# A change to a kernel

A Trainium2 kernel in raw Bass. Each change is traced through the code before it is run; then its result is given, and at the end why.

## The inputs

The reference program's inputs, by name, type and shape:

~~~text
x: float32 [12500, 16]
src: int32 [400000]
dst: int32 [400000]
edge_attr_8: float32 [400000, 8]
node_vec1: float32 [12500, 1]
L0_gnn_W1: float32 [16, 96]
L0_gnn_a_src1: float32 [3, 32]
L0_gnn_a_dst1: float32 [3, 32]
L0_gnn_b1: float32 [96]
L0_gnn_W2: float32 [96, 32]
L0_gnn_a_src2: float32 [1, 32]
L0_gnn_a_dst2: float32 [1, 32]
L0_gnn_b2: float32 [32]
L0_gnn_Wf: float32 [32, 16]
L0_gnn_bf: float32 [16]
L1_gnn_W1: float32 [16, 32]
L1_gnn_b1: float32 [32]
L1_gnn_gamma: float32 [32]
L1_gnn_beta: float32 [32]
L1_gnn_W2: float32 [32, 16]
L1_gnn_b2: float32 [16]
L2_gnn_W1: float32 [64, 32]
L2_gnn_b1: float32 [64]
L2_gnn_W2: float32 [16, 64]
L2_gnn_b2: float32 [16]
L3_gnn_W_msg_tp: float32 [16, 8, 16]
L3_gnn_W_msg_lin: float32 [16, 16]
L3_gnn_W_upd_tp: float32 [16, 16, 16]
L3_gnn_W_upd_lin: float32 [16, 16]
~~~

## The kernel

This version passes the check below. Parts that the changes do not touch are left out, as marked.

~~~python
import numpy as np
import concourse.bass as bass
from concourse import mybir
from contextlib import ExitStack
F32 = mybir.dt.float32
BF16 = mybir.dt.bfloat16
F16 = mybir.dt.float16
I32 = mybir.dt.int32
ALU = mybir.AluOpType
ACT = mybir.ActivationFunctionType
AX = mybir.AxisListType
P = 128
N, E = 12500, 400000
LANE = E // P
CH = 125
NCH = LANE // CH
PAIRS = NCH // 2
GRP = 5
NG = CH // GRP
DG = 4
DC = DG * GRP
SG = NG - DG
# ... lines 23 to 28 left out
D = 16
BE = 4
PC = 40
# ... lines 32 to 38 left out
HID = 64
# ... lines 40 to 75 left out
class Ctx:
    def __init__(self, nc, stack):
        self.nc, self.stack, self.count = nc, stack, 0
    def sb(self, name, shape, dt=F32):
        return self.stack.enter_context(self.nc.sbuf_tensor(name, shape, dt))[tuple(slice(None) for _ in shape)]
    def ps(self, name, shape, dt=F32):
        return self.stack.enter_context(self.nc.psum_tensor(name, shape, dt))[tuple(slice(None) for _ in shape)]
# ... lines 83 to 95 left out
def node_linear(k, name, src, w, out, K, M):
    groups = NT // GRP
    with ExitStack() as st:
# ... lines 99 to 101 left out
        pT = [c.ps(f"{name}_pT{b}", [K, 1024]) for b in range(2)]
        pO = [c.ps(f"{name}_pO{b}", [P, 512]) for b in range(2)]
        staged, transposed, copied, product, evacuated = (
            c.sem(name + s) for s in ("_staged", "_transposed", "_copied", "_product", "_evacuated"))
        with k.nc.Block() as block:
# ... lines 107 to 126 left out
            def _(a):
                def copy(n, b):
                    a.wait_ge(transposed, n + 1)
                    a.activation(tT[b][:, :], pT[b][:, 0:GRP * P], ACT.Copy).then_inc(copied, 1)
                with a.Fori(0, groups // 2) as j:
                    copy(2 * j, 0)
                    copy(2 * j + 1, 1)
            @block.tensor
            def _(pe):
                def transpose(n, b):
                    pe.wait_ge(staged, n + 1)
                    pe.nop(nofuse=True)
                    for g in range(GRP):
                        mm = pe.transpose(pT[b][:, g * P:(g + 1) * P], stage[b][:, g, :], k.ident[:, :])
                    mm.then_inc(transposed, 1)
                def multiply(n, b, first=False):
                    pe.wait_ge(copied, n + 1)
                    if not first:
                        pe.wait_ge(evacuated, n - 1)
                    for g in range(GRP):
                        mm = pe.matmul(pO[b][:, g * M:(g + 1) * M], tT[b][:, g * P:(g + 1) * P], w,
                                       start=True, stop=True)
                    mm.then_inc(product, 1)
# ... lines 150 to 187 left out
def selu(k, name, x, tmp, bias):
    with ExitStack() as st:
# ... lines 190 to 192 left out
        with k.nc.Block() as block:
            @block.vector
            def _(v):
                ch = Chain(v, step)
                ch(v.tensor_tensor(x[:, :, :], x[:, :, :], bc(bias, shape, 1), ALU.add))
# ... lines 198 to 207 left out
def store_nodes(k, name, parts, table):
    with ExitStack() as st:
        c = Ctx(k.nc, st)
        stored = c.sem(name + "_stored")
        with k.nc.Block() as block:
            @block.sync
            def _(s):
                at = 0
                view = table[0:NP, :].rearrange("(t p) f -> p t f", p=P)
                for part in parts:
                    w = part.shape[2]
                    s.dma_start(view[:, :, at:at + w], part).then_inc(stored, 16)
                    at += w
                s.wait_ge(stored, 16 * len(parts))
def vector_block(k, name, body):
    with ExitStack() as st:
        step = Ctx(k.nc, st).sem(name + "_step")
        with k.nc.Block() as block:
            @block.vector
            def _(v):
                body(v, Chain(v, step))
# ... lines 229 to 275 left out
def mend_tables(k, name, order, first_id):
    tab = k.dram(name + "_tab", [NP, 3])
    with ExitStack() as st:
        c = Ctx(k.nc, st)
        node = c.sb(name + "_node", [P, NT, 3])
        row = c.sb(name + "_row", [P, 3])
# ... lines 282 to 287 left out
        vector_block(k, name + "f", fields)
# ... lines 289 to 386 left out
def setup(k, x, src, dst):
    c = k
    with ExitStack() as st:
# ... lines 390 to 396 left out
        with k.nc.Block() as block:
# ... lines 398 to 418 left out
            def _(v):
# ... lines 420 to 426 left out
                ch(v.tensor_scalar(c.ident[:, :], c.iota[:, :], c.part[:, 0:1], None, ALU.is_equal))
                ch(v.tensor_scalar(c.before[:, :], c.iota[:, :], c.part[:, 0:1], None, ALU.is_gt))
                ch(v.memset(c.ones[:, :], 1.0))
                ch(v.tensor_copy(c.ident_b[:, :], c.ident[:, :]))
                ch(v.tensor_scalar(c.ident128_b[:, :], c.ident[:, :], float(P), None, ALU.mult))
# ... lines 432 to 442 left out
SPREAD_PIECE = 4250
SPREAD_PIECES = (E + NP) * SPREAD_F // (P * SPREAD_PIECE) + 1
SPREAD_SIZE = SPREAD_PIECES * P * SPREAD_PIECE
def digits(k, name, src_i, lo, hi):
    with ExitStack() as st:
# ... lines 448 to 453 left out
        vector_block(k, name, body)
def order_tables(k, name, counts, order, lane_edges):
    with ExitStack() as st:
        c = Ctx(k.nc, st)
        pt = c.ps(name + "_pt", [P, 512])
# ... lines 459 to 524 left out
def scan_chunk(v, ch, data, keep, carry, F, op=ALU.mult, op1=ALU.add, at=0):
    for f in range(F):
        ch.loose(v.tensor_tensor_scan(data[:, :, at + f], keep, data[:, :, at + f], carry[:, f:f + 1], op, op1))
    ch.wait()
    ch(v.tensor_copy(carry[:, 0:F], data[:, CH - 1, at:at + F]))
def histogram_steps():
    size = 4 * GRP
    steps = [(at, min(size, DC - at), True) for at in range(0, DC, size)] + [(at, min(size, CH - at), False) for at in range(DC, CH, size)]
    return steps, max(n for _, n, _ in steps)
def histograms(k, c, name):
# ... lines 535 to 538 left out
    oh_lo = [[c.sb(f"{name}_oh_lo{o}{b}", [P, most, P], BF16) for b in range(2)] for o in range(2)]
    oh_hi = [[c.sb(f"{name}_oh_hi{o}{b}", [P, most, NT], BF16) for b in range(2)] for o in range(2)]
    acc = [c.ps(f"{name}_acc{o}", [P, 512]) for o in range(3)]
    iota = c.ps(name + "_iota", [P, P])
# ... lines 543 to 545 left out
    def scalar(a):
        a.wait_ge(zero_made, 1)
        flat = k.spread_buf[:].rearrange("(r p f) -> r p f", p=P, f=SPREAD_PIECE)
        for r in range(SPREAD_PIECES):
            a.dma_start(flat[r], zeros[:, :]).then_inc(zeroed, 16)
        a.wait_ge(zeroed, 16 * SPREAD_PIECES)
    def vector_first(v):
        v.memset(zeros[:, :], 0.0).then_inc(zero_made, 1)
        v.memset(oh_lo[0][0][:, 0:2, :], 0.0).then_inc(cleared, 1)
        v.tensor_copy(iota[:, :], k.iota[:, :]).then_inc(cleared, 1)
        v.wait_ge(cleared, 2)
    def vector(v, ch, i, q, b, landed):
        start, n, _ = steps[q]
        v.wait_ge(used, i * len(steps) + q + 1)
        for first in range(0, n, GRP):
            m = min(GRP, n - first)
            part = slice(first, first + m)
            at = bass.ds(i * CH + start + first, m)
            landed(start + first + 1)
            for o, (lo, hi) in enumerate(digits_of):
                v.tensor_tensor(oh_lo[o][b][:, part, :], bc(lo[:, at], [P, m, P], 2),
                                bc(iota[:, :], [P, m, P], 1), ALU.is_equal).then_inc(ready, 1)
                v.tensor_tensor(oh_hi[o][b][:, part, :], bc(hi[:, at], [P, m, NT], 2),
# ... lines 569 to 573 left out
    def tensor_first(pe):
        pe.wait_ge(cleared, 1)
        for o in range(3):
            mm = pe.matmul(acc[o][:, 0:NT], oh_lo[0][0][:, 0, :], oh_lo[0][0][:, 1, 0:NT], start=True, stop=True,
                           skip_group_check=True)
        mm.then_inc(used, 2)
    def tensor(pe, i, q, b):
        start, n, direct = steps[q]
        pe.wait_ge(ready, i * made[-1] + made[q])
        for o in range(2):
            for g in range(n):
                mm = pe.matmul(acc[2 if o and direct else o][:, 0:NT], oh_lo[o][b][:, g, :], oh_hi[o][b][:, g, :],
                               start=False, stop=True, skip_group_check=True)
        mm.then_inc(used, 1)
# ... lines 588 to 610 left out
def gat_gather(k, name, table, F, heads, edges, maxes, carry, side):
    FX = F - heads
    with ExitStack() as st:
# ... lines 614 to 624 left out
        with k.nc.Block() as block:
# ... lines 626 to 630 left out
            def _(v):
# ... lines 632 to 634 left out
                def chunk(i, b, j):
                    side.vector_chunk(v, ch, i, b, lambda n: v.wait_ge(begun, i * NG + n // GRP + 1))
# ... lines 637 to 832 left out
def count_in_group(k, c, name):
    per = 3
    steps = -(-SG // per)
    pB = [c.ps(f"{name}_pB{b}", [P, 2048]) for b in range(2)]
# ... lines 837 to 856 left out
    def tensor(pe, i, q, b):
        pe.wait_ge(used, i * steps + q + 1)
        for e in range(len(groups(q)) * GRP):
            at = bass.ds(i * CH + DC + q * per * GRP + e, 1)
            pe.matmul(pB[b][:, e * P:(e + 1) * P], k.src_lo[:, at].to_broadcast([P, P]), k.ident_b[:, :],
                      start=True, stop=False)
            mm = pe.matmul(pB[b][:, e * P:(e + 1) * P], k.src_hi[:, at].to_broadcast([P, P]), k.ident128_b[:, :],
                           start=False, stop=True)
        mm.then_inc(rowed, 1)
    return LongSteps(vector, tensor, steps, steps + SG * (GRP + 1), tensor_first=lambda pe: pe.sem_inc(used, 2))
def count_before_group(k, c, name, q0, groups, table_in):
    pB = c.ps(name + "_pB", [P, 1024])
    pT = c.ps(name + "_pT", [P, 512])
    pR = c.ps(name + "_pR", [P, 512])
    iota = c.ps(name + "_iota", [P, P])
    table = k.free_place
    oh_lo = c.sb(name + "_oh_lo", [P, GRP, P], BF16)
# ... lines 874 to 877 left out
    rowed, hot, hotT, looked, added, copied, ranked, laid = (
# ... lines 879 to 882 left out
    def vector(v, ch, i, q):
        n = i * groups + (q - q0)
        at = bass.ds(i * CH + q * GRP, GRP)
        v.wait_ge(added, n + 1)
        v.tensor_tensor(oh_lo[:, :, :], bc(k.src_lo[:, at], [P, GRP, P], 2), bc(iota[:, :], [P, GRP, P], 1),
                        ALU.is_equal).then_inc(hot, 1)
        ch(v.tensor_tensor(oh_hi[:, :, :], bc(k.src_hi[:, at], [P, GRP, NT], 2),
# ... lines 890 to 897 left out
        v.tensor_tensor(k.rank[:, at], r5[:, :], k.rank[:, at], ALU.add).then_inc(ranked, 1)
        v.wait_ge(ranked, n + 1)
    def tensor_first(pe):
        pe.matmul(pT[:, 0:NT], k.ident[:, :], table_in[:, :], start=True, stop=True,
                  skip_group_check=True).then_inc(added, 1)
    def tensor_rows(pe, i, q):
        for g in range(GRP):
            at = bass.ds(i * CH + q * GRP + g, 1)
            mm = pe.matmul(pB[:, g * P:(g + 1) * P], k.src_lo[:, at].to_broadcast([P, P]), k.ident_b[:, :],
                           start=True, stop=True)
        mm.then_inc(rowed, 1)
    def tensor(pe, i, q, direct):
        n = i * groups + (q - q0)
        pe.wait_ge(hotT, n + 1)
        pe.wait_ge(copied, n + 1)
        for g in range(GRP):
            mm = pe.matmul(pR[:, g * NT:(g + 1) * NT], loT[:, g, :], table[:, :], start=True, stop=True)
        mm.then_inc(looked, 1)
        for g in range(GRP):
            mm = pe.matmul(pT[:, 0:NT], oh_lo[:, g, :], oh_hi[:, g, :], start=False, stop=True,
                           skip_group_check=True)
        mm.then_inc(added, 1)
    def scalar(a):
        with a.Fori(0, NCH * groups + 1) as n:
            a.wait_ge(added, n + 1)
            a.activation(table[:, :], pT[:, 0:NT], ACT.Copy).then_inc(copied, 1)
# ... lines 924 to 926 left out
def scatter_column_loop(g, i, j, b, view, M, stage, staged, ready, sent, parts=1):
    g.wait_ge(staged[b], (j + 1) * 16)
    for t in range(SC):
        if parts == 1 and t == 0 or parts > 1 and t % GRP == 0:
            g.wait_ge(ready, i + 1 if parts == 1 else i * NG + (DG + t // GRP + 1))
# ... lines 932 to 944 left out
def match_rows(k, name):
    with ExitStack() as st:
        c = Ctx(k.nc, st)
        src_f = c.sb(name + "_src_f", [P, NCH, PC])
        turned = c.ps(name + "_turned", [PC, NCH * P])
        node = c.sb(name + "_node", [PC, NCH * P], I32)
        part = c.sb(name + "_part", [PC, NCH * P], I32)
        both = c.sb(name + "_both", [PC, 2, NCH * P], F16)
        staged, transposed, step, stored = (c.sem(name + s) for s in ("_staged", "_transposed", "_step", "_stored"))
        with k.nc.Block() as block:
            @block.tensor
            def _(pe):
                pe.wait_ge(staged, 1)
                for i in range(NCH):
                    mm = pe.transpose(turned[:, i * P:(i + 1) * P], src_f[:, i, :], k.ident[:, :])
                mm.then_inc(transposed, 1)
            @block.vector
            def _(v):
# ... lines 963 to 968 left out
                ch(v.tensor_copy(both[:, 1, :], part[:, :]))
                ch(v.tensor_scalar(part[:, :], node[:, :], 10, 7, ALU.logical_shift_right, ALU.logical_shift_left))
                ch(v.tensor_scalar(node[:, :], node[:, :], P - 1, None, ALU.bitwise_and))
                ch(v.tensor_tensor(both[:, 0, :], node[:, :], part[:, :], ALU.add))
            @block.sync
            def _(s):
                s.wait_ge(step, 6)
                for h in range(2):
                    s.dma_start(k.match[h].rearrange("i (c l) -> c i l", l=P),
                                both[:, h, :].rearrange("c (i l) -> c i l", l=P)).then_inc(stored, 16)
                s.wait_ge(stored, 32)
class Match:
    def __init__(self, k, c, name, left):
# ... lines 982 to 984 left out
        self.row = c.sb(name + "_row", [P, 2, PC * P], F16)
# ... lines 986 to 991 left out
        self.acc = [c.ps(f"{name}_acc{b}", [P, 512]) for b in range(2)]
        self.out = c.ps(name + "_out", [P, 512])
# ... lines 994 to 996 left out
    def vector_first(self, v, ch, values):
        k = self.k
        ch(v.tensor_scalar(self.first[:, :], k.iota[:, 0:MJ], float(P), k.part[:, 0:1], ALU.mult, ALU.add))
        grid = k.ident[:, :].rearrange("p (r f) -> p r f", f=D)
# ... lines 1001 to 1017 left out
    def load(self, s, i, m):
        at = slice(m * BE * P, (m + 1) * BE * P)
        for h in range(2):
            s.dma_start(self.row[:, h, at],
                        self.k.match[h][bass.ds(i, 1), at].to_broadcast([P, BE * P])).then_inc(self.rows_in[m], 16)
# ... lines 1023 to 1031 left out
    def multiply(self, pe, i, m):
# ... lines 1033 to 1035 left out
        for j in range(MJ):
            for part in range(PARTS):
                mm = pe.matmul(self.acc[m % 2][:, :],
# ... lines 1039 to 1041 left out
        mm.then_inc(self.multiplied, 1)
# ... lines 1043 to 1049 left out
    def collapse(self, pe, i, m):
# ... lines 1051 to 1053 left out
        at = (m % 2) * 256
        for e in range(BE):
            mm = pe.matmul(self.out[:, at + e * D:at + (e + 1) * D], self.kept[m % 2][:, e * P:(e + 1) * P],
                           self.fold[:, :], start=True, stop=True)
        mm.then_inc(self.folded, 1)
    def empty(self, v, G, i, m):
        n = i * NB + m
        v.wait_ge(self.folded, n + 3)
        at = (m % 2) * 256
        v.tensor_copy(G[:, PCH + m * BE:PCH + (m + 1) * BE, :],
                      self.out[:, at:at + BE * D].rearrange("p (e f) -> p e f", f=D)).then_inc(self.emptied, 1)
class DirectSums:
    BANKS = 4
    def __init__(self, c, name, wide, near=None):
        self.wide, self.near = wide, near
        self.oh_lo = [c.sb(f"{name}_ohl{b}", [P, P]) for b in range(2)]
# ... lines 1070 to 1073 left out
        self.acc = c.ps(name + "_acc", [P, self.BANKS, 512])
# ... lines 1075 to 1077 left out
    def vector_first(self, v, k):
# ... lines 1079 to 1083 left out
        for b in range(2):
            v.memset(self.wide[b][:, :, :], 0.0).then_inc(self.hot, 1)
            v.memset(self.oh_lo[b][:, :], 0.0).then_inc(self.hot, 1)
# ... lines 1087 to 1091 left out
    def products(self, pe, b, start):
        for q in range(self.BANKS):
            mm = pe.matmul(self.acc[:, q, 0:self.w * D], self.oh_lo[b][:, :],
                           self.wide[b][:, q * self.w:(q + 1) * self.w, :].rearrange("p t d -> p (t d)"),
                           start=start, stop=True, skip_group_check=True)
        mm.then_inc(self.added, 1)
    def vector(self, v, k, M, i, d, b):
        m = i * DC + d
        at = bass.ds(i * CH + d, 1)
        v.wait_ge(self.added, m + 1)
        v.tensor_tensor(self.oh_lo[b][:, :], self.iota, k.src_lo[:, at].to_broadcast([P, P]),
                        ALU.is_equal).then_inc(self.made, 1)
        v.tensor_tensor(self.oh_hi[b], self.iota[:, 0:NT], k.src_hi[:, at].to_broadcast([P, NT]),
                        ALU.is_equal).then_inc(self.hot, 1)
        v.wait_ge(self.hot, m + 5)
        v.tensor_tensor(self.wide[b][:, :, :], bc(self.oh_hi[b], [P, NT, D], 2),
                        M[:, bass.ds(d, 1), 0:D].to_broadcast([P, NT, D]), ALU.mult).then_inc(self.made, 1)
    def tensor(self, pe, i, d, b):
        pe.wait_ge(self.made, (i * DC + d) * 2 + 2)
        self.products(pe, b, False)
    def vector_last(self, v, out):
        v.wait_ge(self.added, NCH * DC + 2)
        for q in range(self.BANKS):
            v.tensor_copy(out[:, q * self.w:(q + 1) * self.w, :],
                          self.acc[:, q, 0:self.w * D].rearrange("p (t d) -> p t d", d=D)).then_inc(self.out_sem, 1)
def release_messages(g, b, j, sent, mfree):
    g.wait_ge(sent[b], (j + 1) * (16 * SC))
    g.nop(nofuse=True).then_inc(mfree[b], 1)
def sheaf_edges(k, name, table, scans, messages, first, carry, w1, b1, w2, b2, direct, wide):
    F = D + 1
    with ExitStack() as st:
        c = Ctx(k.nc, st)
        G = [c.sb(f"{name}_G{b}", [P, CH, F]) for b in range(2)]
        X = [c.sb(f"{name}_X{b}", [P, CH, F]) for b in range(2)]
        M = [c.sb(f"{name}_M{b}", [P, CH, F]) for b in range(2)]
        O = c.sb(name + "_O", [P, CH, D])
        stage = [c.sb(f"{name}_stage{b}", [P, CH], I32) for b in range(2)]
        rstage = [c.sb(f"{name}_rstage{b}", [P, SC], I32) for b in range(2)]
        V = c.sb(name + "_V", [P, CH, 2, D])
        T = c.sb(name + "_T", [P, CH, 2, D])
        dots = c.sb(name + "_dots", [P, CH, 4])
        sq = c.sb(name + "_sq", [P, GRP, 4, D])
# ... lines 1134 to 1145 stand in the diff
        free = [c.sem(f"{name}_free{b}") for b in range(2)]
        sent = [c.pool_dma_sem(f"{name}_sent{b}") for b in range(2)]
        mfree = [c.sem(f"{name}_mfree{b}") for b in range(2)]
        loaded = [c.sem(f"{name}_loaded{b}") for b in range(2)]
        stored = c.sem(name + "_stored")
# ... lines 1151 to 1157 stand in the diff
                def gather(i, b, j):
                    gather_column_loop(g, i, j, b, table, G, stage, staged, free, 1, got)
                def scatter(i, b, j):
                    scatter_column_loop(g, i, j, b, messages, M, rstage, rstaged, messaged, sent)
                for b in range(2):
                    g.sem_inc(mfree[b], 1)
                gather(0, 0, 0)
                with g.Fori(0, PAIRS - 1) as j:
                    gather(2 * j + 1, 1, j)
                    scatter(2 * j, 0, j)
                    gather(2 * j + 2, 0, j + 1)
                    release_messages(g, 0, j, sent, mfree)
                    scatter(2 * j + 1, 1, j)
                    release_messages(g, 1, j, sent, mfree)
                gather(NCH - 2, 1, PAIRS - 1)
                scatter(NCH - 3, 0, PAIRS - 1)
                gather(NCH - 1, 0, PAIRS)
                release_messages(g, 0, PAIRS - 1, sent, mfree)
                scatter(NCH - 2, 1, PAIRS - 1)
                release_messages(g, 1, PAIRS - 1, sent, mfree)
                scatter(NCH - 1, 0, PAIRS)
                g.wait_ge(sent[0], 16 * SC * (PAIRS + 1))
            @block.vector
            def _(v):
                for b in range(2):
                    v.sem_inc(free[b], 1)
                ch = Chain(v, step)
                ch(v.memset(carry[:, 0:D], 0.0))
                sums.vector_first(v, k)
                def take_off(out, y, n, part):
                    ch(v.tensor_tensor(T[:, :, 1, :], V[:, :, n, :], bc(part, [P, CH, D], 2), ALU.mult))
                    ch(v.tensor_tensor(out, y, T[:, :, 1, :], ALU.subtract))
                def reflect(out, y, n):
                    tmp = T[:, :, 1, :]
                    ch(v.tensor_tensor(tmp, y, V[:, :, n, :], ALU.mult))
                    ch(v.tensor_reduce(dot[:, :], tmp, axis=AX.X, op=ALU.add))
                    ch(v.tensor_tensor(dot[:, :], dot[:, :], dots[:, :, n], ALU.mult))
                    take_off(out, y, n, dot[:, :])
                def chunk(i, b, j, direct_before):
# ... lines 1197 to 1202 left out
                    def pair_group(q):
                        at = bass.ds(q * GRP, GRP)
                        ch(v.tensor_copy(pair[:, :, 0, :], G[b][:, at, 0:D]))
                        v.tensor_copy(pair[:, :, 1, :], X[b][:, at, 0:D]).then_inc(paired, 1)
                    def evacuate(q):
                        v.wait_ge(vectored, i * NG + q + 1)
                        v.tensor_tensor(V[:, bass.ds(q * GRP, GRP), :, :].rearrange("p c n d -> p c (n d)"),
                                        pV[:, 0:GRP * 2 * D].rearrange("p (c n) -> p c n", c=GRP),
                                        bc(b2[:, :], [P, GRP, 2 * D], 1), ALU.add).then_inc(evacuated, 1)
                    def group_dots(q):
                        at = bass.ds(q * GRP, GRP)
                        ch.loose(v.tensor_tensor(sq[:, :, 0:2, :], V[:, at, :, :], V[:, at, :, :], ALU.mult))
                        ch.loose(v.tensor_tensor(sq[:, :, 2, :], V[:, at, 0, :], G[b][:, at, 0:D], ALU.mult))
                        ch(v.tensor_tensor(sq[:, :, 3, :], V[:, at, 1, :], X[b][:, at, 0:D], ALU.mult))
                        ch(v.tensor_reduce(dots[:, at, :], sq[:, :, :, :], axis=AX.X, op=ALU.add))
                    def spread_column(d, half):
                        if direct_before:
                            sums.vector(v, k, M[1 - b], i - 1, d, half)
                    def group_step(q, half=None):
                        v.wait_ge(transposed, i * NG + q + 1)
                        pair_group(q + 1)
                        v.wait_ge(evacuated, i * NG + q)
# ... lines 1225 to 1229 left out
                    v.wait_ge(transposed, i * NG + 1)
# ... lines 1231 to 1239 left out
                    with v.Fori(DC, NG - 1) as q:
                        ch.enter(q - DC, 5)
                        group_step(q)
                        ch.leave(NG - 1 - DC, 5)
                    v.wait_ge(evacuated, i * NG + (NG - 1))
                    group_dots(NG - 2)
                    evacuate(NG - 1)
                    v.wait_ge(evacuated, (i + 1) * NG)
                    group_dots(NG - 1)
# ... lines 1249 to 1251 left out
                    ch(v.tensor_scalar(lengths, lengths, 2.0, None, ALU.mult))
                    ch(v.tensor_tensor(dots[:, :, 2:4], dots[:, :, 2:4], lengths, ALU.mult))
                    if direct_before:
                        v.wait_ge(sums.made, i * (2 * DC))
                    A = T[:, :, 0, :]
                    v.wait_ge(mfree[b], j + 1)
                    take_off(A, X[b][:, :, 0:D], 1, dots[:, :, 3])
                    reflect(A, A, 0)
                    ch(v.tensor_tensor(M[b][:, :, 0:D], A, bc(X[b][:, :, D], [P, CH, D], 2), ALU.mult))
                    v.tensor_copy(M[b][:, :, D], k.src_i[:, cols(i)]).then_inc(messaged, 1)
                    v.wait_ge(stored, (i + 1) * 16)
                    take_off(A, G[b][:, :, 0:D], 0, dots[:, :, 2])
                    reflect(A, A, 1)
                    v.tensor_tensor(O[:, :, :], A, bc(G[b][:, :, D], [P, CH, D], 2),
                                    ALU.mult).then_inc(free[b], 1)
                    v.wait_ge(free[b], j + 2)
                    for f in range(D):
                        ch.loose(v.tensor_tensor_scan(O[:, :, f], keep, O[:, :, f], carry[:, f:f + 1],
                                                      ALU.mult, ALU.add))
                    ch.wait()
                    v.tensor_copy(carry[:, 0:D], O[:, CH - 1, :]).then_inc(scanned, 1)
                    v.wait_ge(scanned, i + 1)
                per = 2 + F + 1 + 5 * NG + 4 + 2 * (2 + 5) + 1 + D
                chunk(0, 0, 0, False)
                with v.Fori(0, PAIRS) as j:
                    ch.enter(j, 2 * per)
                    chunk(2 * j + 1, 1, j, True)
                    chunk(2 * j + 2, 0, j + 1, True)
                    ch.leave(PAIRS, 2 * per)
                v.nop(nofuse=True)
                with v.Fori(0, DC // 2) as m:
                    sums.vector(v, k, M[0], NCH - 1, 2 * m, 0)
                    sums.vector(v, k, M[0], NCH - 1, 2 * m + 1, 1)
                sums.vector_last(v, direct)
            @block.tensor
            def _(pe):
                def chunk(i, direct_before):
# ... lines 1289 to 1316 stand in the diff
                    with pe.Fori(0, DC // 2) as m:
                        for half in range(2):
# ... lines 1319 to 1328 stand in the diff
                    chunk(2 * j + 2, True)
                with pe.Fori(0, DC // 2) as m:
                    sums.tensor(pe, NCH - 1, 2 * m, 0)
                    sums.tensor(pe, NCH - 1, 2 * m + 1, 1)
            @block.scalar
# ... lines 1334 to 1344 stand in the diff
                        relu(i * NG + q)
                        copy(i * NG + q + 1)
                    relu(i * NG + (NG - 1))
                over_chunks(a, chunk)
            @block.sync
            def _(s):
                s.sem_inc(stored, 16)
                def load(i, b):
                    load_indices(s, k.src_lanes, stage, staged, i, b)
                    s.dma_start(X[b][:, :, :], rows(table_view(k, F, E))[:, cols(i), :]).then_inc(loaded[b], 16)
                def load_ranks(i, b, j):
                    s.wait_ge(mfree[b], j + 1)
                    load_indices(s, k.rank_lanes, rstage, rstaged, i, b, DC, SC)
                def chunk(i, b, more, ranks=None):
                    s.wait_ge(scanned, i + 1)
                    s.dma_start(rows(scans)[:, cols(i), :], O[:, :, :]).then_inc(stored, 16)
                    if more:
                        load(i + 2, b)
                    if ranks:
                        load_ranks(*ranks)
                load(0, 0)
                load(1, 1)
                load_ranks(0, 0, 0)
                load_ranks(1, 1, 0)
                chunk(0, 0, True)
                with s.Fori(0, PAIRS - 1) as j:
                    chunk(2 * j + 1, 1, True, (2 * j + 2, 0, j + 1))
                    chunk(2 * j + 2, 0, True, (2 * j + 3, 1, j + 1))
                chunk(NCH - 2, 1, False, (NCH - 1, 0, PAIRS))
                chunk(NCH - 1, 0, False)
                s.wait_ge(stored, 16 * (NCH + 1))
def src_order_scan(k, name, messages, scans, carry, F, find_keep):
    with ExitStack() as st:
        c = Ctx(k.nc, st)
        G = [c.sb(f"{name}_G{b}", [P, SC, F]) for b in range(2)]
        O = [c.sb(f"{name}_O{b}", [P, SC, D]) for b in range(2)]
        prev = c.sb(name + "_prev", [P, 1])
# ... lines 1382 to 1441 left out
def product_edges(k, name, attr, messages, first, w, direct, wide):
    with ExitStack() as st:
# ... lines 1444 to 1446 left out
        M = [c.sb(f"{name}_M{b}", [P, CH, D]) for b in range(2)]
# ... lines 1448 to 1451 left out
        pT = c.ps(name + "_pT", [P, 1024])
        pM = c.ps(name + "_pM", [P, 512])
        sums = DirectSums(c, name + "d", wide, c.ps(name + "_near", [P, 512])[:, :])
# ... lines 1455 to 1458 left out
        dfree, used, step, outered, transposed, copied, product, silued = (
# ... lines 1460 to 1462 left out
        with k.nc.Block() as block:
            @block.gpsimd
            def _(g):
                for b in range(2):
                    g.sem_inc(mfree[b], 1)
                def scatter(i, b, j):
                    scatter_column_loop(g, i, j, b, messages, M, rstage, rstaged, silued, sent, NG)
# ... lines 1470 to 1477 left out
            def _(v):
                ch = Chain(v, step)
                ch(v.memset(begin[:, :], 0.0))
                def chunk(i, b, j):
# ... lines 1482 to 1486 left out
                    def outer_products(q):
                        at = bass.ds(q * GRP, GRP)
                        v.wait_ge(transposed, i * NG + q + 1)
                        v.tensor_tensor(outer[:, :, :, :], bc(X[b][:, at, :], [P, GRP, D, DE], 3),
                                        bc(A[b][:, at, :], [P, GRP, D, DE], 2), ALU.mult).then_inc(outered, 1)
# ... lines 1492 to 1494 left out
                    v.wait_ge(silued, i * NG + DG)
                    v.nop(nofuse=True)
                    with v.Fori(0, DC // 2) as m:
                        outer_products(2 * m + (DG + 1))
                        sums.vector(v, k, M[b], i, 2 * m, 0)
                        outer_products(2 * m + (DG + 2))
                        sums.vector(v, k, M[b], i, 2 * m + 1, 1)
                    v.wait_ge(sums.made, (i + 1) * (2 * DC))
                    v.wait_ge(outered, (i + 1) * NG)
# ... lines 1504 to 1506 left out
                sums.vector_first(v, k)
                over_chunks(v, chunk, ch, 2 + D + 1)
                sums.vector_last(v, direct)
            @block.tensor
            def _(pe):
                pe.sem_inc(transposed, 1)
                def transpose(n):
                    pe.wait_ge(outered, n + 1)
                    for g in range(GRP):
                        mm = pe.transpose(pT[:, g * P:(g + 1) * P],
                                          outer[:, g, :, :].rearrange("p i j -> p (i j)"), k.ident[:, :])
                    mm.then_inc(transposed, 1)
                def multiply(n):
                    pe.wait_ge(copied, n + 1)
                    for g in range(GRP):
                        mm = pe.matmul(pM[:, g * D:(g + 1) * D], outT[:, g * P:(g + 1) * P], w[:, :],
                                       start=True, stop=True)
                    mm.then_inc(product, 1)
                def chunk(i, b, j):
                    with pe.Fori(0, DG + 1) as q:
                        transpose(i * NG + q)
                        multiply(i * NG + q)
                    with pe.Fori(0, DC // 2) as m:
                        for half in range(2):
                            n = i * NG + 2 * m + (DG + 1 + half)
                            transpose(n)
                            sums.tensor(pe, i, 2 * m + half, half)
                            multiply(n)
                sums.tensor_first(pe)
                over_chunks(pe, chunk)
            @block.scalar
            def _(a):
                def chunk(i, b, j):
# ... lines 1540 to 1542 left out
                    with a.Fori(0, NG) as q:
                        n = i * NG + q
                        a.wait_ge(transposed, n + 2)
                        a.activation(outT[:, :], pT[:, 0:GRP * P], ACT.Copy).then_inc(copied, 1)
# ... lines 1547 to 1573 left out
def program(nc, x, src, dst, attr, w, out):
    with ExitStack() as st:
# ... lines 1576 to 1578 left out
        k.ident = k.sb("ident", [P, P])
        k.iota = k.sb("iota", [P, P])
        k.part = k.sb("part", [P, 1])
        k.before = k.sb("before", [P, P])
# ... lines 1583 to 1585 left out
        k.earlier = k.sb("earlier", [P, GRP * P])
# ... lines 1587 to 1634 left out
def load_small(k, name, copies):
    with ExitStack() as st:
        loaded = Ctx(k.nc, st).sem(name + "_loaded")
        with k.nc.Block() as block:
            @block.sync
            def _(s):
                with k.nc.allow_non_contiguous_dma("small weights"):
                    for dst, src in copies:
                        s.dma_start(dst, src).then_inc(loaded, 16)
                s.wait_ge(loaded, 16 * len(copies))
def row_bc(ap, n=P):
    return ap.rearrange("(a f) -> a f", a=1).to_broadcast([n, ap.shape[0]])
def gat1(k, w, dst, carry, first, y):
# ... lines 1648 to 1653 left out
    with ExitStack() as st:
        c = Ctx(nc, st)
        w1 = c.sb("g1_w1", [D, H1 * C1])
# ... lines 1657 to 1659 left out
        b1 = c.sb("g1_b1", [P, H1 * C1])
        w2 = c.sb("g1_w2", [H1 * C1, C2 + 2])
# ... lines 1662 to 1666 left out
        vector_block(k, "g1z", lambda v, ch: ch(v.memset(w1d[:, :], 0.0)))
        load_small(k, "g1l", [
            (w1[:, :], w["L0_gnn_W1"]),
            (a1[:, 0, :], row_bc(w["L0_gnn_a_src1"].rearrange("h c -> (h c)"), D)),
            (a1[:, 1, :], row_bc(w["L0_gnn_a_dst1"].rearrange("h c -> (h c)"), D)),
            (b1[:, :], row_bc(w["L0_gnn_b1"])),
            (w2[:, 0:C2], w["L0_gnn_W2"]),
# ... lines 1674 to 1676 left out
        def fold(v, ch):
            for s in range(2):
                ch(v.tensor_tensor(a1[:, s, :], a1[:, s, :], w1[:, :], ALU.mult))
                ch(v.tensor_reduce(wa[:, s, :], a1[:, s, :].rearrange("p (h c) -> p h c", h=H1), axis=AX.X,
                                   op=ALU.add))
                ch(v.tensor_tensor(t2[:, s, :], a2[:, s, :], w2[:, 0:C2], ALU.mult))
                ch(v.tensor_reduce(w2[:, C2 + s:C2 + s + 1], t2[:, s, :], axis=AX.X, op=ALU.add))
        vector_block(k, "g1f", fold)
        node_linear(k, "g1a", k.x, wa[:, :, :].rearrange("p s h -> p (s h)"), al, D, 2 * H1)
        store_nodes(k, "g1t", [k.x[:, :, :], al[:, :, 0:H1]], tab)
        with ExitStack() as s1:
            c1 = Ctx(nc, s1)
            k.dst_lo, k.dst_hi = (c1.sb(n, [P, LANE], BF16) for n in ("dst_lo", "dst_hi"))
            with ExitStack() as s0:
                dst_i = Ctx(nc, s0).sb("dst_again", [P, LANE], I32)
                load_small(k, "dl", [(dst_i[:, :], dst.rearrange("(p c) -> p c", p=P))])
# ... lines 1693 to 1701 left out
        with ExitStack() as s3:
# ... lines 1703 to 1709 left out
            with ExitStack() as s4:
                tmp = Ctx(nc, s4).sb("g1_tmp", [P, NT, H1 * C1])
                selu(k, "g1s", h1, tmp, b1[:, :])
            node_linear(k, "g1c2", h1, w2[:, :], h2, H1 * C1, C2 + 2)
# ... lines 1714 to 1738 left out
def gat_normalise(k, name, agg, x, pself, heads, FX, c):
# ... lines 1740 to 1751 left out
    vector_block(k, name, body)
def gat2(k, w, carry, first, y):
# ... lines 1754 to 1758 left out
    with ExitStack() as st:
        c = Ctx(nc, st)
        b2 = c.sb("g2_b2", [P, C2])
# ... lines 1762 to 1765 left out
        load_small(k, "g2l", [(b2[:, :], row_bc(w["L0_gnn_b2"])), (wf[:, :], w["L0_gnn_Wf"]),
# ... lines 1767 to 1772 left out
        with ExitStack() as s3:
# ... lines 1774 to 1778 left out
            with ExitStack() as s4:
                tmp = Ctx(nc, s4).sb("g2_tmp", [P, NT, C2])
                selu(k, "g2s", agg[:, :, 0:C2], tmp, b2[:, :])
# ... lines 1782 to 1785 left out
        vector_block(k, "g2r", residual)
# ... lines 1787 to 1802 left out
def gcn(k, w, carry, y, scan16, tab16, tab16b):
    nc = k.nc
    HG = 32
    with ExitStack() as st:
        c = Ctx(nc, st)
        k.free_place = c.sb("c_free_place", [P, NT])
        w1, w2 = c.sb("c_w1", [D, HG]), c.sb("c_w2", [HG, D])
        b1, gamma, beta = (c.sb(n, [P, HG]) for n in ("c_b1", "c_gamma", "c_beta"))
        b2 = c.sb("c_b2", [P, D])
# ... lines 1812 to 1814 left out
        load_small(k, "cl", [(w1[:, :], w["L1_gnn_W1"]), (w2[:, :], w["L1_gnn_W2"]),
                             (b1[:, :], row_bc(w["L1_gnn_b1"])), (gamma[:, :], row_bc(w["L1_gnn_gamma"])),
                             (beta[:, :], row_bc(w["L1_gnn_beta"])), (b2[:, :], row_bc(w["L1_gnn_b2"]))])
        vector_block(k, "cd", lambda v, ch: ch(v.tensor_scalar(
            dinv[:, :], k.by_dst["count"][:, :], 1.0, None, ALU.add)))
        root_inverse(k, "cr", dinv[:, :], dinv[:, :], 1.0)
        def aggregate(name, values, table, side):
            vector_block(k, name + "a", lambda v, ch: ch(v.tensor_tensor(
# ... lines 1823 to 1830 left out
            vector_block(k, name + "f", finish)
# ... lines 1832 to 1834 left out
        with ExitStack() as s2:
            h = Ctx(nc, s2).sb("c_h", [P, NT, HG])
            node_linear(k, "ch", agg, w1[:, :], h, D, HG)
            batch_norm_relu(k, "cn", h, b1, gamma, beta, HG)
            node_linear(k, "co", h, w2[:, :], y, HG, D)
        aggregate("c2", y[:, :, :], tab16b, lambda k, c, n: count_before_group(
            k, c, n, DG + half, SG - half, k.free_place))
        def residual(v, ch):
            ch(v.tensor_tensor(y[:, :, :], agg[:, :, :], bc(b2[:, :], [P, NT, D], 1), ALU.add))
            ch(v.tensor_tensor(y[:, :, :], y[:, :, :], k.x[:, :, :], ALU.add))
        vector_block(k, "cs", residual)
        layer_norm(k, "cy", y, k.x)
def batch_norm_relu(k, name, h, b1, gamma, beta, HG):
    with ExitStack() as st:
# ... lines 1849 to 1853 left out
        pS = c.ps(name + "_pS", [P, 512])
        step, ready, summed, rooted = (c.sem(name + s) for s in ("_step", "_ready", "_summed", "_rooted"))
        shape = [P, NT, HG]
        with k.nc.Block() as block:
            @block.tensor
            def _(pe):
                for n in range(2):
                    pe.wait_ge(ready, n + 1)
                    pe.matmul(pS[:, n * HG:(n + 1) * HG], k.ones[:, :], part[:, :],
                              start=True, stop=True).then_inc(summed, 1)
            @block.scalar
            def _(a):
                a.wait_ge(ready, 3)
                a.activation(var[:, :], var[:, :], ACT.Sqrt).then_inc(rooted, 1)
            @block.vector
            def _(v):
                ch = Chain(v, step)
                ch(v.tensor_tensor(h[:, :, :], h[:, :, :], bc(b1[:, :], shape, 1), ALU.add))
                ch(v.tensor_tensor(t[:, :, :], h[:, :, :], bc(k.node_mask[:, :], shape, 2), ALU.mult))
                v.tensor_reduce(part[:, :], t[:, :, :].rearrange("p t f -> p f t"), axis=AX.X,
                                op=ALU.add).then_inc(ready, 1)
                v.wait_ge(summed, 1)
                ch(v.tensor_scalar(mean[:, :], pS[:, 0:HG], 1.0 / N, None, ALU.mult))
                ch(v.tensor_tensor(h[:, :, :], h[:, :, :], bc(mean[:, :], shape, 1), ALU.subtract))
                ch(v.tensor_tensor(t[:, :, :], h[:, :, :], h[:, :, :], ALU.mult))
                ch(v.tensor_tensor(t[:, :, :], t[:, :, :], bc(k.node_mask[:, :], shape, 2), ALU.mult))
                v.tensor_reduce(part[:, :], t[:, :, :].rearrange("p t f -> p f t"), axis=AX.X,
                                op=ALU.add).then_inc(ready, 1)
                v.wait_ge(summed, 2)
                v.tensor_scalar(var[:, :], pS[:, HG:2 * HG], 1.0 / N, 1e-5, ALU.mult, ALU.add).then_inc(ready, 1)
                v.wait_ge(rooted, 1)
                ch(v.reciprocal(var[:, :], var[:, :]))
                ch(v.tensor_tensor(var[:, :], var[:, :], gamma[:, :], ALU.mult))
                ch(v.tensor_tensor(h[:, :, :], h[:, :, :], bc(var[:, :], shape, 1), ALU.mult))
                ch(v.tensor_tensor(h[:, :, :], h[:, :, :], bc(beta[:, :], shape, 1), ALU.add))
                ch(v.tensor_scalar(h[:, :, :], h[:, :, :], 0.0, None, ALU.max))
def sheaf(k, w, carry, first, y, scan16, messages):
    nc = k.nc
# ... lines 1892 to 1910 stand in the diff
            (w2[HID:2 * HID, 1, :], W2.rearrange("o h -> h o")),
            (b2[:, 0:D], row_bc(w["L2_gnn_b2"])), (b2[:, D:2 * D], row_bc(w["L2_gnn_b2"]))])
        def degrees(v, ch):
            ch(v.tensor_copy(xd[:, :, 0:D], k.x[:, :, :]))
            ch(v.tensor_tensor(xd[:, :, D], k.by_dst["count"][:, :], k.by_src["count"][:, :], ALU.add))
            ch(v.tensor_tensor(xd[:, :, D], xd[:, :, D], k.src_direct[:, :], ALU.add))
        vector_block(k, "sd", degrees)
        root_inverse(k, "sr", xd[:, :, D], xd[:, :, D], 1e-5)
# ... lines 1919 to 1925 stand in the diff
        first_src = c.sb("s_first_src", [P, 1], I32)
        first_src_f = c.sb("s_first_src_f", [P, 1])
        load_small(k, "sf", [(first_src_f[:, :], rows(messages, LS)[:, 0, D:D + 1])])
        vector_block(k, "si", lambda v, ch: ch(v.tensor_copy(first_src[:, :], first_src_f[:, :])))
        mend_tables(k, "sm", k.by_src, first_src)
        src_order_scan(k, "ss", messages, scan16, carry, D + 1, True)
        lane_carries(k, "sq", carry[:, 0:D], D, k.by_src, ALU.add, scan16)
        extract(k, "sw", scan16, k.by_src, y, D, ALU.add)
        def residual(v, ch):
            ch(v.tensor_tensor(y[:, :, :], y[:, :, :], agg[:, :, :], ALU.add))
            ch(v.tensor_tensor(y[:, :, :], y[:, :, :], direct[:, :, :], ALU.add))
            ch(v.tensor_tensor(y[:, :, :], y[:, :, :], bc(xd[:, :, D], [P, NT, D], 2), ALU.mult))
            ch(v.tensor_tensor(y[:, :, :], y[:, :, :], k.x[:, :, :], ALU.add))
            ch(v.tensor_scalar(y[:, :, :], y[:, :, :], 0.0, None, ALU.max))
            ch(v.tensor_tensor(y[:, :, :], y[:, :, :], k.x[:, :, :], ALU.add))
        vector_block(k, "sv", residual)
        layer_norm(k, "sy", y, k.x)
def product(k, w, carry, first, y, scan16, messages, attr):
    nc = k.nc
    tab = k.dram("tab6", [NP, D])
    norm_lin = 1.0 / float(np.float32(np.sqrt(D)))
    norm_upd = 1.0 / float(np.float32(np.sqrt(D * D)))
    with ExitStack() as st:
        c = Ctx(nc, st)
        wm = c.sb("p_wm", [P, D])
        wl = c.sb("p_wl", [D, D])
        wu = c.sb("p_wu", [P, 2, D])
        wo = c.sb("p_wo", [D, D])
        agg = c.sb("p_agg", [P, NT, D])
        direct = c.sb("p_direct", [P, NT, D])
        load_small(k, "pl", [
            (wm[:, :], w["L3_gnn_W_msg_tp"].rearrange("i j h -> (i j) h")), (wl[:, :], w["L3_gnn_W_msg_lin"]),
            (wu[:, 0, :], w["L3_gnn_W_upd_tp"][0:D // 2].rearrange("i j h -> (i j) h")),
            (wu[:, 1, :], w["L3_gnn_W_upd_tp"][D // 2:D].rearrange("i j h -> (i j) h")),
            (wo[:, :], w["L3_gnn_W_upd_lin"])])
        store_nodes(k, "pt", [k.x[:, :, :]], tab)
        spread(k, "pp", k.x, D, tab, first[:, 0:D])
        product_edges(k, "pe", attr, messages, first, wm, direct, (y, agg))
        src_order_scan(k, "ps", messages, scan16, carry, D, False)
        lane_carries(k, "pc", carry[:, 0:D], D, k.by_src, ALU.add, scan16)
        extract(k, "px", scan16, k.by_src, y, D, ALU.add)
        vector_block(k, "pj", lambda v, ch: ch(v.tensor_tensor(y[:, :, :], y[:, :, :], direct[:, :, :], ALU.add)))
        node_linear(k, "pn", y, wl[:, :], agg, D, D)
        vector_block(k, "pq", lambda v, ch: ch(v.tensor_scalar(
            agg[:, :, :], agg[:, :, :], norm_lin, None, ALU.mult)))
        u = c.sb("p_u", [P, NT, D])
        for half in range(2):
            with ExitStack() as s3:
# ... lines 1974 to 1978 left out
                vector_block(k, f"po{half}", outer)
# ... lines 1980 to 1997 left out
        vector_block(k, "pr", residual)
# ... lines 1999 to 2019 left out
~~~

## The check

Each version is built for the chip and then run in the instruction-level simulator with its race detector on. The run must end, and the outputs must be finite and agree with the reference within bounds. A version can fail by a data race, a semaphore race, a deadlock, NaN or inf, wrong values, a read of memory that it has not written, or a refusal by the build. The simulator fills memory that was never written with NaN and refuses most reads of bytes that still belong to an earlier tile.

## Change 1, to the kernel above

~~~diff
--- before.py
+++ after.py
@@ -1134,12 +1134,12 @@
         dot = c.sb(name + "_dot", [P, CH])
         begin = c.sb(name + "_begin", [P, CH])
         pair = c.sb(name + "_pair", [P, GRP, 2, D])
-        pairT = c.sb(name + "_pairT", [2 * D, 2, GRP * P // 2])
-        hid = c.sb(name + "_hid", [P, 2, GRP * P // 2])
-        both = c.ps(name + "_pTV", [P, 1024])
-        pT, pV = both[0:2 * D, 0:GRP * P], both[:, GRP * P:GRP * P + GRP * 2 * D]
-        pH = c.ps(name + "_pH", [P, 2, 512])
-        sums = DirectSums(c, name + "d", wide)
+        pairT = c.sb(name + "_pairT", [P, 2, P])
+        hid = c.sb(name + "_hid", [P, GRP * P])
+        mid = c.ps(name + "_pHT", [P, 1024])
+        pH, pT = mid[:, 0:GRP * P], mid[:, GRP * P:GRP * P + 2 * P]
+        pV = c.ps(name + "_pV", [P, GRP * 2 * D])
+        sums = DirectSums(c, name + "d", wide, c.ps(name + "_near", [P, 512])[:, :])
         staged = [c.sem(f"{name}_staged{b}") for b in range(2)]
         rstaged = [c.sem(f"{name}_rstaged{b}") for b in range(2)]
         got = [c.pool_dma_sem(f"{name}_got{b}") for b in range(2)]
@@ -1151,7 +1151,7 @@
         messaged, scanned, step, paired, transposed, copied, hidden, relued, vectored, evacuated = (
             c.sem(name + s) for s in ("_messaged", "_scanned", "_step", "_paired", "_transposed", "_copied",
                                       "_hidden", "_relued", "_vectored", "_evacuated"))
-        HALF = GRP * P // 2
+        STACK = P // (2 * D)
         with k.nc.Block() as block:
             @block.gpsimd
             def _(g):
@@ -1289,28 +1289,27 @@
                     def transpose(n):
                         pe.wait_ge(paired, n + 1)
                         pe.nop(nofuse=True)
+                        pe.transpose(pT[:, 0:P], pair[:, 0:STACK, :, :].rearrange("p g n d -> p (g n d)"),
+                                     k.ident[:, :])
+                        pe.transpose(pT[0:2 * D, P:2 * P], pair[:, STACK, :, :].rearrange("p n d -> p (n d)"),
+                                     k.ident[:, :]).then_inc(transposed, 1)
+                    def hidden_layer(n):
                         for g in range(GRP):
-                            mm = pe.transpose(pT[:, g * P:(g + 1) * P],
-                                              pair[:, g, :, :].rearrange("p n d -> p (n d)"), k.ident[:, :])
-                        mm.then_inc(transposed, 1)
-                    def hidden_layer(n):
-                        pe.wait_ge(copied, n + 1)
-                        for h in range(2):
-                            mm = pe.matmul(pH[:, h, 0:HALF], w1[:, :], pairT[:, h, :], start=True, stop=True)
+                            mm = pe.matmul(pH[:, g * P:(g + 1) * P], w1[:, g % STACK, :], pairT[:, g // STACK, :],
+                                           start=True, stop=True)
                         mm.then_inc(hidden, 1)
                     def vectors(n):
                         pe.wait_ge(relued, n + 1)
-                        flat = hid[:, :, :].rearrange("p a q -> p (a q)")
                         for g in range(GRP):
-                            mm = pe.matmul(pV[:, g * 2 * D:(g + 1) * 2 * D], flat[:, g * P:(g + 1) * P], w2[:, :],
+                            mm = pe.matmul(pV[:, g * 2 * D:(g + 1) * 2 * D], hid[:, g * P:(g + 1) * P], w2[:, :],
                                            start=True, stop=True)
                         mm.then_inc(vectored, 1)
                     def group_step(q, d=None, half=0):
+                        pe.wait_ge(copied, i * NG + q + 1)
+                        transpose(i * NG + q + 1)
                         hidden_layer(i * NG + q)
-                        transpose(i * NG + q + 1)
                         if d is not None:
                             sums.tensor(pe, i - 1, d, half)
-                        pe.wait_ge(copied, i * NG + q + 2)
                         vectors(i * NG + q)
                     transpose(i * NG)
                     group_step(0)
@@ -1319,10 +1318,13 @@
                             group_step(2 * m + (1 + half), 2 * m + half if direct_before else None, half)
                     with pe.Fori(DC + 1, NG - 1) as q:
                         group_step(q)
+                    pe.wait_ge(copied, i * NG + NG)
                     hidden_layer(i * NG + (NG - 1))
                     pe.wait_ge(evacuated, i * NG + (NG - 1))
                     vectors(i * NG + (NG - 1))
                 sums.tensor_first(pe)
+                pe.matmul(pT[:, :], sums.oh_lo[0][:, :], wide[0][:, 0:2 * P // D, :].rearrange("p t d -> p (t d)"),
+                          start=True, stop=True)
                 chunk(0, False)
                 with pe.Fori(0, PAIRS) as j:
                     chunk(2 * j + 1, True)
@@ -1334,11 +1336,11 @@
             def _(a):
                 def copy(n):
                     a.wait_ge(transposed, n + 1)
-                    a.activation(pairT[:, :, :].rearrange("p a q -> p (a q)"), pT[:, 0:GRP * P],
+                    a.activation(pairT[:, :, :].rearrange("p a q -> p (a q)"), pT[:, :],
                                  ACT.Copy).then_inc(copied, 1)
                 def relu(n):
                     a.wait_ge(hidden, n + 1)
-                    a.activation(hid[:, :, :], pH[:, :, 0:HALF], ACT.Relu, bias=b1[:, 0:1]).then_inc(relued, 1)
+                    a.activation(hid[:, :], pH[:, :], ACT.Relu, bias=b1[:, 0:1]).then_inc(relued, 1)
                 def chunk(i, b, j):
                     copy(i * NG)
                     with a.Fori(0, NG - 1) as q:
@@ -1892,19 +1894,23 @@
     tab = k.dram("tab5", [NP, D + 1])
     with ExitStack() as st:
         c = Ctx(nc, st)
-        w1 = c.sb("s_w1", [2 * D, 2, HID])
+        STACK = P // (2 * D)
+        w1 = c.sb("s_w1", [P, STACK, 2, HID])
         b1 = c.sb("s_b1", [2 * HID, 1])
         w2 = c.sb("s_w2", [2 * HID, 2, D])
         b2 = c.sb("s_b2", [P, 2 * D])
         xd = c.sb("s_xd", [P, NT, D + 1])
         direct = c.sb("s_direct", [P, NT, D])
         agg = c.sb("s_agg", [P, NT, D])
-        vector_block(k, "sz", lambda v, ch: ch(v.memset(w2[:, :, :], 0.0)))
+        def clear(v, ch):
+            ch(v.memset(w2[:, :, :], 0.0))
+            ch(v.memset(w1[:, :, :, :], 0.0))
+        vector_block(k, "sz", clear)
         W1, W2 = w["L2_gnn_W1"], w["L2_gnn_W2"]
-        load_small(k, "sl", [
-            (w1[0:2 * D, 0, :], W1.rearrange("h i -> i h")),
-            (w1[0:D, 1, :], W1[:, D:2 * D].rearrange("h i -> i h")),
-            (w1[D:2 * D, 1, :], W1[:, 0:D].rearrange("h i -> i h")),
+        load_small(k, "sl", [copy for g in range(STACK) for copy in (
+            (w1[2 * D * g:2 * D * (g + 1), g, 0, :], W1.rearrange("h i -> i h")),
+            (w1[2 * D * g:2 * D * g + D, g, 1, :], W1[:, D:2 * D].rearrange("h i -> i h")),
+            (w1[2 * D * g + D:2 * D * (g + 1), g, 1, :], W1[:, 0:D].rearrange("h i -> i h")))] + [
             (b1[0:HID, :], w["L2_gnn_b1"].rearrange("(h a) -> h a", a=1)),
             (b1[HID:2 * HID, :], w["L2_gnn_b1"].rearrange("(h a) -> h a", a=1)),
             (w2[0:HID, 0, :], W2.rearrange("o h -> h o")),
@@ -1919,7 +1925,7 @@
         store_nodes(k, "st", [xd[:, :, :]], tab)
         spread(k, "sp", xd, D + 1, tab, first[:, 0:D + 1])
         sheaf_edges(k, "se", tab, scan16, messages, first, carry,
-                    w1[:, :, :].rearrange("p a h -> p (a h)"), b1, w2[:, :, :].rearrange("p a h -> p (a h)"), b2,
+                    w1[:, :, :, :].rearrange("p g a h -> p g (a h)"), b1, w2[:, :, :].rearrange("p a h -> p (a h)"), b2,
                     direct, (y, agg))
         lane_carries(k, "sc", carry[:, 0:D], D, k.by_dst, ALU.add, scan16)
         extract(k, "sx", scan16, k.by_dst, agg, D, ALU.add)
~~~

### Trace

1. The diff in order.
- Hunk 1: `pairT` becomes [P, 2, P] and `hid` [P, 640]. `mid` is two PSUM banks holding `pH` (floats 0..639) and `pT` (640..895). `pV` becomes its own tensor of 160 floats. `sums` now gets a PSUM `near`.
- Hunk 2: `HALF` goes and `STACK` = 128 // 32 = 4 arrives.
- Hunk 3: two transposes replace five. The hidden layer becomes five matmuls, with `w1[:, g % STACK, :]` against `pairT[:, g // STACK, :]`. In `group_step` the `copied` wait moves to the front and the transpose now precedes the hidden layer.
- Hunk 4: adds a `copied` wait before the last hidden layer, and one matmul into `pT` after `tensor_first`.
- Hunk 5: `copy` and `relu` read the new views.
- Hunk 6: `w1` becomes [P, 4, 2, HID], cleared and then loaded block by block.
- Hunk 7: the call passes a three-dimensional `w1`.

2. Constants: LANE = 3125, NCH = 25, NG = 25, DC = 20, PAIRS = 12. `groups = NT // GRP` and NP > N suit NT = 100, though its defining line is left out; `DirectSums` then writes 25*16 = 400 floats in each of 4 banks.

3. Shapes of the transposes. `pair[:, 0:4, :, :]` flattens to 128 contiguous columns, so `pT[:, 0:P]` receives [128,128], with row 32g+16n+d holding group g. The second takes [128,32] to `pT[0:32, 128:256]`. `pT` floats 640..895 lie wholly in bank 1 of `mid`. `pH` blocks g = 0..3 fill bank 0 and g = 4 is floats 512..639, in bank 1. No instruction's output crosses a bank.

4. Values. For g = 0..3, `w1[:, g, :]` is nonzero only in rows 32g..32g+31, which match block g of `pairT[:, 0, :]`. For g = 4, `g % 4` is 0 and `pairT[:, 1, :]` has its data in rows 0..31. The swapped half is loaded in rows 32g..32g+15 and 32g+16..32g+31 as before. The clear is a separate `vector_block`, before `load_small`, whose count follows `len(copies)`. The weights come out right.

5. Rows 32..127 of `pT[:, 128:256]` are never written by a transpose, yet `copy` reads them. Could NaN times a zero weight enter `pH`? The added `pe.matmul(pT[:, :], sums.oh_lo[0][:, :], wide[0][:, 0:16, :]...)` writes 256 columns on 128 partitions, and both operands are memset to 0.0 in `vector_first`. Those rows become 0. Later matmuls with start=True in bank 1 clear bits, not data, as the Trainium skill's PSUM page states, so the zeros persist through every trip.

6. Is that added read ordered against its operands? It follows `sums.tensor_first`, whose body is left out, but whose products read the same zeroed operands. The first overwrite of `oh_lo[0]` is in chunk 1, where `sums.vector` runs after the vector engine has passed `v.wait_ge(transposed, ...)` in chunk 0. Matmuls complete in program order on TensorE, as the skill's TensorE page says, so a transposed increment proves the added matmul finished.

7. Bank 1 is now shared by `pT` and part of `pH`. Do TensorE and ScalarE meet there? First trip: `transpose(0)` sets transposed 1, and `copy(0)` sets copied 1. `group_step(0)` waits copied 1, then paired 2, writes `pT` (transposed 2), and writes `pH` (hidden 1). ScalarE meanwhile is held at `a.wait_ge(hidden, 1)`. It then runs `relu(0)` and `copy(1)`; TensorE runs only `vectors(0)` until `pe.wait_ge(copied, 2)`. In the middle, at q = 10 of chunk i, copied i*25+11 implies that relu of q = 9 and copy of q = 10 finished, and the next relu waits for a hidden that comes after the transposes. Strict alternation holds in bank 1.

8. Last trip: `group_step(23)` transposes group 24. `pe.wait_ge(copied, i * NG + NG)` then holds hidden(24) until `copy(24)` has left bank 1. `vectors(24)` waits relued, so the next chunk's `transpose` starts with ScalarE out of the bank.

9. SBUF hazards. `copy(q+1)` overwrites `pairT` after `relu(q)`, which waited for hidden(q), the last reader. `relu(q)` overwrites `hid` after hidden(q), issued and completed after `vectors(q-1)`. After the first group of a chunk, `pair` is rewritten only after `v.wait_ge(transposed, i * NG + q + 1)`, and the increment sits on the second transpose, later than the first in completion order.

10. `pV`: `vectors(q)` follows the wait for paired q+2. `pair_group(q+1)` comes after `evacuate(q-1)` on VectorE by the group pattern, and its `ch` wait stands between. The exact lines 1225 to 1229 are left out; the relative order of paired wait and `vectors` is unchanged. The last group keeps `pe.wait_ge(evacuated, ...)`. `pV` no longer shares a bank with `pT`.

11. Deadlock? The paired wait now comes ahead of hidden(q). Paired q+2 needs transposed q+1 and VectorE past `evacuate(q-1)`, which needs vectored q, set by the preceding step. Copied q+1 needs relu(q-1) and transposed q+1, both past. No wait points forward. The dropped copied q+2 wait reappears at the next step's start.

12. PSUM space: 2 + 1 + 1 + 4 = 8 banks if each tensor takes whole banks. `pV` asks for only 640 bytes. Were tensors packed without rounding, `near` would start at float 1184 and `acc` at 1696, so block 0 would span 1696..2095 and cross float 2048, breaking the one-bank rule for a matmul. Other buffers such as `pM` are written as 512 for 80 used floats, while `iota` is [P, P]. The Trainium skill does not say how the raw allocator rounds, and the printed lines do not settle it. This remains the open risk.

13. `near` as `iota`: each comparison has one PSUM input beside an SBUF one, legal for VectorE. Only VectorE touches that bank if it is whole. `product_edges` hands `DirectSums` the same kind of view.

14. Weighing: the riskiest new access is `pH` and `pT` sharing bank 1, closed by the `copied` wait heading `group_step` and the one before the last hidden layer. The NaN hazard is closed by the added matmul. No printed line leads to a certain fault; the remaining doubt is the placement of the 160-float `pV`, which would most likely appear as a build refusal or bank conflict. The forecast is a pass.

Verdict before the run: it passes the check (chance of passing: 77 in 100).

### Result

The version passed the check. It also gave the right result on a Trainium2 chip.

## Why change 1 passed

A near version failed with a data race:

~~~text
PsumBankConflict: PSUM bank conflict (core 0): PE WRITE(se_pHT) and the earlier PE WRITE(se_pHT) both use PSUM bank 0, partitions 0-31, and nothing orders them: the earlier instruction is PE instruction #35625 and engine PE is only synchronized with PE instructions through #35622. PSUM collision: two Tensor Engine matmuls from different row tiles (stationary operands at SBUF partitions 0 and 32, tiling mode 32x128) write the same PSUM bank quadrant (partitions 0-127 and 0-127) without ordering. The PE array runs different row tiles of one tiling mode concurrently; on trn2 this is NRT error 1004 (PSUM_COLLISION) at 4 or more fp32 columns per matmul and silently wrong sums at 1-2 columns.
[cut]
~~~

From that version to this one:

~~~diff
--- before.py
+++ after.py
@@ -1296,6 +1296,5 @@
                     def hidden_layer(n):
                         for g in range(GRP):
-                            at = slice(g % STACK * 2 * D, (g % STACK + 1) * 2 * D)
-                            mm = pe.matmul(pH[:, g * P:(g + 1) * P], w1[at, :], pairT[at, g // STACK, :],
+                            mm = pe.matmul(pH[:, g * P:(g + 1) * P], w1[:, g % STACK, :], pairT[:, g // STACK, :],
                                            start=True, stop=True)
                         mm.then_inc(hidden, 1)
@@ -1896,5 +1895,6 @@
     with ExitStack() as st:
         c = Ctx(nc, st)
-        w1 = c.sb("s_w1", [P, 2, HID])
+        STACK = P // (2 * D)
+        w1 = c.sb("s_w1", [P, STACK, 2, HID])
         b1 = c.sb("s_b1", [2 * HID, 1])
         w2 = c.sb("s_w2", [2 * HID, 2, D])
@@ -1903,10 +1903,13 @@
         direct = c.sb("s_direct", [P, NT, D])
         agg = c.sb("s_agg", [P, NT, D])
-        vector_block(k, "sz", lambda v, ch: ch(v.memset(w2[:, :, :], 0.0)))
+        def clear(v, ch):
+            ch(v.memset(w2[:, :, :], 0.0))
+            ch(v.memset(w1[:, :, :, :], 0.0))
+        vector_block(k, "sz", clear)
         W1, W2 = w["L2_gnn_W1"], w["L2_gnn_W2"]
-        load_small(k, "sl", [copy for at in range(0, P, 2 * D) for copy in (
-            (w1[at:at + 2 * D, 0, :], W1.rearrange("h i -> i h")),
-            (w1[at:at + D, 1, :], W1[:, D:2 * D].rearrange("h i -> i h")),
-            (w1[at + D:at + 2 * D, 1, :], W1[:, 0:D].rearrange("h i -> i h")))] + [
+        load_small(k, "sl", [copy for g in range(STACK) for copy in (
+            (w1[2 * D * g:2 * D * (g + 1), g, 0, :], W1.rearrange("h i -> i h")),
+            (w1[2 * D * g:2 * D * g + D, g, 1, :], W1[:, D:2 * D].rearrange("h i -> i h")),
+            (w1[2 * D * g + D:2 * D * (g + 1), g, 1, :], W1[:, 0:D].rearrange("h i -> i h")))] + [
             (b1[0:HID, :], w["L2_gnn_b1"].rearrange("(h a) -> h a", a=1)),
             (b1[HID:2 * HID, :], w["L2_gnn_b1"].rearrange("(h a) -> h a", a=1)),
@@ -1923,5 +1926,5 @@
         spread(k, "sp", xd, D + 1, tab, first[:, 0:D + 1])
         sheaf_edges(k, "se", tab, scan16, messages, first, carry,
-                    w1[:, :, :].rearrange("p a h -> p (a h)"), b1, w2[:, :, :].rearrange("p a h -> p (a h)"), b2,
+                    w1[:, :, :, :].rearrange("p g a h -> p g (a h)"), b1, w2[:, :, :].rearrange("p a h -> p (a h)"), b2,
                     direct, (y, agg))
         lane_carries(k, "sc", carry[:, 0:D], D, k.by_dst, ALU.add, scan16)
~~~

The easiest place to break is the hidden layer. Its matmuls for g = 0..3 all write `pH` in bank 0 of `mid`, and no wait stands between them.

The near version sliced both operands by partition, `w1[at, :]` and `pairT[at, g // STACK, :]`, starting at 0, 32, 64 and 96. Each matmul then ran on its own 32-row tile. The message reports stationary operands at partitions 0 and 32, "tiling mode 32x128", writing one bank quadrant unordered; likely g = 0 and g = 1. The rule is in the message and in the Trainium skill's PSUM page: different row tiles may not access one PSUM bank at the same time, and software must keep them apart.

Here `w1[:, g % STACK, :]` and `pairT[:, g // STACK, :]` start at partition 0 and span all 128, so every hidden matmul uses the same full-height tile. The group is selected by zeros instead: `ch(v.memset(w1[:, :, :, :], 0.0))`, then loads into rows 32g to 32g+31 of block g.

Full height makes g = 4 read rows 32 to 127 of the second half of `pairT`. The matmul into `pT[:, :]` after `sums.tensor_first(pe)` puts zeros in those rows of `pT`, and `copy` carries them into `pairT`, so zero weights never meet NaN.

The trace in hindsight. The forecast was right, but the decisive hazard was never raised. Step 1 quotes the deciding operand, `w1[:, g % STACK, :]`, and step 4 checks it for values only; row tiles appear in no step. Steps 5 and 7 hold on recount: rows 32..127 get zeros, and the `copied` wait separates TensorE from ScalarE in bank 1.

Step 14 is incomplete in naming the `pH`/`pT` sharing as the riskiest access, since the near run broke on two TensorE writes in bank 0.

The pass settles step 12's doubt: the placement of `pV` caused neither a refusal nor a conflict. Steps 2, 10 and 13 leaned on left-out lines (the value of `NT`, the place of `evacuate`, the use of `near` as `iota`).

To carry over. When several small-contraction matmuls are packed from stacked partitions, check the start partition and height of each stationary operand: different row tiles of one tiling mode must not write the same PSUM bank quadrant unordered, whereas full-height operands with zeroed weights share one tile, provided every padded row read has been written, does not still belong to an earlier tile, and is finite.
